# A change to a kernel

A Trainium2 kernel in raw Bass. Each change is traced through the code before it is run; then its result is given, and at the end why.

## The inputs

The reference program's inputs, by name, type and shape:

~~~text
x: float32 [32, 128, 2048]
cond_128: float32 [32, 128]
fside_S_0: float32 [128]
L0_cond_W0: float32 [128, 128]
L0_cond_b0: float32 [128]
L0_cond_W1: float32 [128, 128]
L0_cond_b1: float32 [128]
L0_cond_W2: float32 [128, 8]
L0_cond_b2: float32 [8]
L0_cond_weight: float32 [8, 128, 128, 1]
L0_cond_bias_k: float32 [8, 128]
L0_ffn_W: float32 [2048, 2048]
L0_ffn_bias: float32 [2048]
L0_ffn_A: float32 [16, 16, 2048]
L0_ffn_Bf: float32 [16, 2048, 16]
L0_ffn_coeffs: float32 [16]
L0_ffn_scales: float32 [16]
L1_cond_weight: float32 [128, 32, 9]
L1_cond_c_weight: float32 [128, 128]
L1_ffn_up: float32 [16, 128, 512]
L1_ffn_down: float32 [16, 512, 128]
L1_ffn_perm: int32 [2048]
~~~

## The kernel

This version passes the check below. Parts that the changes do not touch are left out, as marked.

~~~python
import concourse.bass as bass
from concourse import mybir
from contextlib import ExitStack
F32 = mybir.dt.float32
F32R = mybir.dt.float32r
I32 = mybir.dt.int32
ALU = mybir.AluOpType
ACT = mybir.ActivationFunctionType
AX = mybir.AxisListType
P = 128
NB, C, L = 32, 128, 2048
DC = L // P
HALF = L // 2
# ... lines 14 to 16 left out
G, GC, TAPS, S = 4, 32, 9, 4
Q = L // S
H, M = 16, 512
MC = M // P
RB = 512
BLOCKS = NB * C // RB
SB = RB // C
LEAD = 20
def wait(eng, sem, value):
    if isinstance(value, int) and value <= 0:
        return
    eng.wait_ge(sem, value)
def fp32(ap):
    return ap.bitcast(F32)
QUADS = 32
FINAL = QUADS // 2
EARLY = 16
# ... lines 34 to 47 stand in the diff
    def __init__(self, nc, ctx):
        def sb(name, shape, dt=F32):
# ... lines 50 to 53 left out
        self.u_s = sb("u_s", [P, L + 4])
        self.x1_s = sb("x1_s", [P, 2, HALF])
        self.cbias = sb("cbias", [P, G, NB])
        self.w_hi = [sb(f"w_hi{k}", [P, 4, 512], F32R) for k in range(7)]
        self.w_lo = [sb(f"w_lo{k}", [P, 4, 512], F32R) for k in range(7)]
        self.res_out = [sem(f"res_out{m}") for m in range(4)]
        self.cw_in, self.pad_ready = sem("cw_in"), sem("pad_ready")
        self.w_in = [sem(f"w_in{j}") for j in range(4)]
        self.wsplit_hi, self.wsplit_lo = sem("wsplit_hi"), sem("wsplit_lo")
# ... lines 63 to 76 left out
def moves(place, before=TILES):
    return sum(2 - resident(t) for t in range(before) if room(t) == place)
def sweep(q):
    return q // 8
def batch(q, j):
    return 4 * (q % 8) + j
def mix_slot(n):
    return ITEMS * (n // 8) + MIX_SLOT[n % 8]
def mixed_at(q, t):
    return [n for n in range(8 * FINAL, 8 * QUADS) if mix_slot(n) == ITEMS * q + t]
def biased_at(q, t, delay):
    return [n for n in range(8 * FINAL) if ITEMS * (n // 8) + BIAS_SLOT[n % 8] + delay == ITEMS * q + t]
def place_of(n):
    q, i = divmod(n, 8)
    if q < FINAL:
        return batch(q, i // 2), HALVES[sweep(q)][0], i % 2
    blk, p = PIECES[i]
    return batch(q, 2 * p + blk // 2), HALVES[sweep(q)][0], blk % 2
def layer0_block(nc, sh, x, x_t, cond_w, bias_k, cond_t, w0, b0, w1, b1, w2, b2, w_t, bias, lora_a, lora_b, coeffs, scales,
                 conv_w, ctx_w, fside, ident, up, down, aggw_d, weff_d, t_d, xb_d, x1_d):
    with ExitStack() as ctx:
# ... lines 98 to 102 left out
        tw_hi, tw_lo = sh.w_hi, sh.w_lo
# ... lines 104 to 129 left out
        ps_v = ctx.enter_context(nc.psum_tensor("ps_v", [P, 2, HALF], F32))
# ... lines 131 to 136 left out
        ps_h0, ps_h1 = ps_v[:, 0, 0:NB], ps_v[:, 0, P:P + NB]
        ps_lg, ps_b, ps_att = ps_v[0:NB, 1, 0:K], ps_v[:, 0, 0:NB], ps_v[:, 1, P:P + NB]
        ps_w = [ps_v[:, n // 2, n % 2 * 512:(n % 2 + 1) * 512] for n in range(4)]
# ... lines 140 to 142 left out
        bias_s = rs_s = x_n2[:, 0, :]
        res = [sh.u_s[:, 1028:1540], sh.u_s[:, 1540:2052], x_n2[:, 1, 0:512], x_n2[:, 1, 512:1024]]
# ... lines 145 to 148 left out
        ring_raw = [[raw[2 * p][:, 0:512], raw[2 * p][:, 512:1024], raw[2 * p][:, 0:512], s1[:, p, :],
                     raw[2 * p + 1][:, 0:512], raw[2 * p + 1][:, 512:1024], raw[2 * p][:, 512:1024]] for p in range(2)]
# ... lines 151 to 157 stand in the diff
        wt_moved = [sem(f"wt_moved{j}") for j in range(10)]
        mlp_mm, mlp_act, sm_step = sem("mlp_mm"), sem("mlp_act"), sem("sm_step")
# ... lines 160 to 163 left out
        t_ready, twhi_ready, twlo_ready = sem("t_ready"), sem("twhi_ready"), sem("twlo_ready")
        raw_in = [sem(f"raw_in{j}") for j in range(4)]
        agg_in, agghi_ready, agglo_ready = sem("agg_in"), sem("agghi_ready"), sem("agglo_ready")
        bias_in, sums_ready, rs_mm, rs_ready = sem("bias_in"), sem("sums_ready"), sem("rs_mm"), sem("rs_ready")
        res_in, res_set, e_ready, mixed = [sem(f"res_in{m}") for m in range(4)], sem("res_set"), sem("e_ready"), sem("mixed")
        vhi_ready, vlo_ready, mix_mm = sem("vhi_ready"), sem("vlo_ready"), sem("mix_mm")
        s_ready, hi_ready, lo_ready, item_mm = sem("s_ready"), sem("hi_ready"), sem("lo_ready"), sem("item_mm")
        u_read, y_read = [sem(f"u_read{p}") for p in range(2)], [sem(f"y_read{p}") for p in range(2)]
        r_in = [[sem(f"r_in{p}{blk}") for blk in range(4)] for p in range(2)]
        r_out = [[sem(f"r_out{p}{blk}") for blk in range(4)] for p in range(2)]
        tw_in = [sem(f"tw_in{j}") for j in range(2)]
        mix_in, mix_out = sem("mix_in"), sem("mix_out")
# ... lines 176 to 179 left out
        def room_free(eng, place, before=TILES):
# ... lines 181 to 187 left out
        def freed_chunks(q, t):
            n = 2 * (ITEMS * (q - QUADS + 1) + t - 6)
            return range(n, n + 2) if 0 <= n < EARLY else ()
        def piece(d, n):
            b, half, sub = place_of(n)
            return d[b, :, 2 * half + sub, :]
        def half_sum(q, p, blk):
            n = 8 * q + PIECES.index((blk, p))
            b, half = batch(q, 2 * p + blk // 2), HALVES[sweep(q)][0]
# ... lines 197 to 202 left out
        def mixes(q):
            return ((q % 8 - 1, 0), (q % 8 - 1, 1)) if 1 <= q % 8 <= 4 and q < 24 else ()
        def mix_count(q):
            return 8 * sweep(q) + 2 * (q % 8 - 1)
        def product_from(q, t, n):
            g = ITEMS * q + t + n
            return divmod(g, ITEMS) if 0 <= g < LAST else None
# ... lines 210 to 216 left out
        def sum_piece(eng, engine, q, c):
            n = mix_count(q) + c
            half = HALVES[sweep(q) + 1][0]
            total = sums[half].rearrange("p (b n) -> p b n", b=2)[:, :, c * 256:(c + 1) * 256]
            top, low = mix[:, 0:2, :], mix[:, 2:4, :]
            if q == 1:
                engine.tensor_tensor(total, top, low, ALU.add).then_inc(sums_ready, 1)
            else:
                eng.wait_ge(sums_ready, sums_count(n - 1))
                engine.tensor_tensor(total, total, top, ALU.add).then_inc(sums_ready, 1)
                eng.wait_ge(sums_ready, sums_count(n) - 1)
                engine.tensor_tensor(total, total, low, ALU.add).then_inc(sums_ready, 1)
        @block.sync
        def _(sp):
# ... lines 231 to 254 left out
            def load_bias(half):
                sp.dma_start(bias_s, bias.rearrange("(a n) -> a n", a=1)[:, half * HALF:(half + 1) * HALF]
                             .to_broadcast([P, HALF])).then_inc(bias_in, 16)
            def load_res(n):
# ... lines 259 to 263 left out
                wait(sp, sh.res_out[m], 16 * (n // 4))
                sp.dma_start(res[m], piece(x.rearrange("b c (s q) -> b c s q", s=S) if n < 8 * FINAL else xb_d, n)).then_inc(res_in[m], 16)
            def load_r(q, p, blk):
                v_room_free(sp, q, p, blk)
                sp.dma_start(r_s[p][blk], half_sum(q, p, blk)).then_inc(r_in[p][blk], 16)
            def load_mix(q, i, c):
                oh, dh = HALVES[sweep(q) + 1]
                n = mix_count(q) + c
                if n == 0:
                    for place in range(10):
                        sp.wait_ge(wt_moved[place], 16 * moves(place))
                    for j in range(2):
                        sp.wait_ge(aggw_out[j], 16 * 4)
                wait(sp, mix_out, 16 * n)
                for e in range(2):
# ... lines 279 to 284 stand in the diff
                    load_a(0)
                if n == 1:
# ... lines 287 to 298 left out
            def slot(q, t):
                if q == 8 and t == 3:
# ... lines 301 to 322 stand in the diff
                            sp.wait_ge(sh.res_out[m], 16 * 2 * 25)
# ... lines 324 to 331 stand in the diff
                c, j = t // 2, t // 2 % 2
                half = t % 2
                pe.wait_ge(alo_ready, c + 1)
                wait(pe, tile_sum, t - 1)
                for kc in range(KC):
                    if t < 2:
                        pe.wait_ge(blo_ready, 2 * half + kc + 1)
                    for w, b in ((a_hi, b_hi), (a_hi, b_lo), (a_lo, b_hi)):
                        for n in range(2):
                            at = half * HALF + n * 512
                            mm = nc.tensor.matmul(acc[t % 2][:, n * 512:(n + 1) * 512], w[j][:, kc, :],
                                                  b[:, kc, at:at + 512],
# ... lines 344 to 346 left out
            def mix_experts(half):
                for c in range(4):
                    wait(pe, aggw_ready, 4 * (half - 1) + c + 1)
                    here = slice(32 * c, 32 * (c + 1))
                    nc.tensor.matmul(ps_w[c], bd[here].rearrange("p b g -> p (b g)"),
                                     experts[here, half * 512:(half + 1) * 512], start=True, stop=True).then_inc(aggw_mm, 1)
            def product(q, t):
                g, k, p = ITEMS * q + t, t // 2, t % 2
                pe.wait_ge(lo_ready, g + 1)
                if q == 0 and p == 0:
                    pe.wait_ge(twlo_ready, 21 + {T_B11: 1, T_B21: 2, T_B22: 3, T_T3: 4, T_T1: 5, T_T2: 6, T_T4: 7}[k])
                    if k < 2:
                        pe.wait_ge(tile_sum, TILES - 1 + k)
                elif q % 8 == 0 and p == 0:
                    pe.wait_ge(twlo_ready, 28 + 4 * (7 * (q // 8 - 1) + k + 1))
# ... lines 362 to 368 left out
                for dc in range(4):
                    for n, (a, w) in enumerate(((hi, tw_hi), (hi, tw_lo), (lo, tw_hi))):
# ... lines 371 to 373 left out
            def mix_v(n):
                i = n - 8 * FINAL
                blk, p = PIECES[n % 8]
                j = 2 * p + blk // 2
                pe.wait_ge(vlo_ready, i + 1)
                wait(pe, mixed, i - 3)
                if n % 8 == 0:
# ... lines 381 to 387 stand in the diff
                                          stop=(a is agg_lo))
                mm.then_inc(mix_mm, 1)
# ... lines 390 to 396 stand in the diff
                mm.then_inc(rs_mm, 1)
            for t in range(TILES):
# ... lines 399 to 402 left out
                elif t == 1:
# ... lines 404 to 406 left out
                elif t == 2:
                    pe.wait_ge(mlp_act, 2)
                    nc.tensor.matmul(ps_lg, h1[:], w2_s[:], start=True, stop=True).then_inc(mlp_mm, 1)
                elif t == 4:
# ... lines 411 to 414 left out
                elif t == 6:
                    pe.wait_ge(sm_step, 8)
                    nc.tensor.matmul(ps_b, bk_s[:], bd[0:K, :, 0], start=True, stop=True).then_inc(mlp_mm, 1)
# ... lines 418 to 433 stand in the diff
                                                  ctx_w_s[:, g * GC:(g + 1) * GC], ctx_c_s, start=True, stop=True)
                    mm.then_inc(ctx_mm, 1)
                for n in mixed_at(q, t):
# ... lines 437 to 443 left out
        def v_ready(eng, n):
            q = n // 8
            blk, p = PIECES[n % 8]
            if blk in (R11, R12):
                eng.wait_ge(y_read[p], 3 * q + (1 if blk == R11 else 3))
            else:
                eng.wait_ge(u_read[p], 4 * q + (3 if blk == R22 else 4))
        @block.scalar
        def _(act):
# ... lines 453 to 480 left out
            def split(q, t):
                g, k, p = ITEMS * q + t, t // 2, t % 2
                source_ready(act, q, k, p)
                wait(act, item_mm, g - RING + 1)
                if 0 < g < RING:
                    act.wait_ge(tile_mm, TILES)
                nc.scalar.activation(ring_hi[g % RING][:].rearrange("p a n -> p (a n)"), ring_raw[p][k],
                                     ACT.Copy).then_inc(hi_ready, 1)
# ... lines 489 to 512 left out
            def store_mixed(n):
                act.wait_ge(aggw_mm, n + 1)
                wait(act, aggw_out[n % 2], 16 * (n // 2))
                nc.scalar.activation(aggw_stage[n % 2], ps_w[n % 4], ACT.Copy).then_inc(aggw_ready, 1)
                act.wait_ge(aggw_ready, n + 1)
                at = n % 4 * HALF + n // 4 * 512
                act.dma_start(aggw_d[:, at:at + 512], aggw_stage[n % 2]).then_inc(aggw_out[n % 2], 16)
            def store_r(q, p, blk):
                v_ready(act, 8 * q + PIECES.index((blk, p)))
                act.dma_start(half_sum(q, p, blk), r_s[p][blk]).then_inc(r_out[p][blk], 16)
            def split_agg(q):
                act.wait_ge(agg_in, 64 * (q - FINAL + 1))
                wait(act, mix_mm, 8 * (q - FINAL))
                nc.scalar.activation(agg_hi[:], agg[:], ACT.Copy).then_inc(agghi_ready, 1)
            def split_v(n):
                i = n - 8 * FINAL
                blk, p = PIECES[n % 8]
                v_ready(act, n)
                wait(act, mix_mm, i - 1)
                nc.scalar.activation(v_hi[n % 2][:], r_s[p][blk], ACT.Copy).then_inc(vhi_ready, 1)
# ... lines 533 to 536 left out
            def take_rows(half):
                act.wait_ge(rs_mm, half + 1)
                if half == 0:
                    act.wait_ge(res_set, 8 * FINAL)
                else:
                    act.wait_ge(e_ready, 64)
                nc.scalar.activation(rs_s, ps_v[:, 0, :], ACT.Copy).then_inc(rs_ready, 1)
            def add_bias_of_mix(n):
                b, half, sub = place_of(n)
                act.wait_ge(rs_ready, half + 1)
                act.wait_ge(res_set, n - 1)
                if n == 8 * FINAL:
                    act.wait_ge(mlp_act, 4)
                if n == 8 * 24:
                    act.wait_ge(mix_out, 16 * 24)
                nc.scalar.activation(e_room(n), rs_s[:, sub * 512:(sub + 1) * 512], ACT.Identity,
                                     scale=aggb_s[:, b:b + 1]).then_inc(e_ready, 1)
            def store_res(n):
                if n < 8 * FINAL:
                    act.wait_ge(res_set, n + 1)
                else:
                    act.wait_ge(mixed, n - 8 * FINAL + 1)
                act.dma_start(piece(xb_d if n < 8 * FINAL else x1_d, n), res[n % 4]).then_inc(sh.res_out[n % 4], 16)
            def load_tw(n, k):
                oh, dh = HALVES[n]
                act.wait_ge(item_mm, ITEMS * (8 * n - 1) + 2 * k + 2)
# ... lines 563 to 568 left out
                act.dma_start(fp32(tw_lo[k][:]), src).then_inc(tw_in[k % 2], 16)
            def split_tw(n, k):
                act.wait_ge(tw_in[k % 2], 16 * ((3 if k % 2 else 4) * (n - 1) + k // 2 + 1))
                nc.scalar.activation(tw_hi[k][:], fp32(tw_lo[k][:]), ACT.Copy).then_inc(twhi_ready, 1)
            def split_early(n):
                act.wait_ge(sh.w_in[n % 4], 16 * (n // 4 + 1))
                act.wait_ge(item_mm, ITEMS * (QUADS - 1) + 2 * (n // 4) + 2)
                nc.scalar.activation(tw_hi[n // 4][:, n % 4, :], w_stage[n % 5], ACT.Copy).then_inc(sh.wsplit_hi, 1)
            def store_mix(q, i, c):
# ... lines 578 to 616 stand in the diff
            for dst, src in ((b0_s, b0.rearrange("(p a) -> p a", a=1)), (w1_s, w1), (b1_s, b1.rearrange("(p a) -> p a", a=1)),
                             (w2_s, w2), (b2_s, b2.rearrange("(a k) -> a k", a=1).to_broadcast([NB, K])), (bk_s, bias_k)):
                pool.dma_start(dst[:], src).then_inc(mlp_in, 16)
            pool.dma_start(id_s[:], ident[0:NB, 0:NB]).then_inc(const_in, 16)
# ... lines 621 to 623 left out
            def make_t(i):
# ... lines 625 to 627 left out
                if i == 0:
                    nc.gpsimd.tensor_tensor(sums[0], b1, b2, ALU.add).then_inc(sums_ready, 1)
                else:
                    nc.gpsimd.tensor_tensor(sums[0], sums[0], b1, ALU.add).then_inc(sums_ready, 1)
                    pool.wait_ge(sums_ready, 2 * i + 1)
                    nc.gpsimd.tensor_tensor(sums[0], sums[0], b2, ALU.add).then_inc(sums_ready, 1)
                pool.wait_ge(sums_ready, 2 * i + 2)
                wait(pool, twlo_ready, 7 * i)
                nc.gpsimd.tensor_tensor(tmp[0], b22, b12, ALU.subtract).then_inc(t_ready, 1)
                pool.wait_ge(t_ready, 4 * i + 1)
                nc.gpsimd.tensor_tensor(b12, b12, b11, ALU.subtract).then_inc(t_ready, 1)
                pool.wait_ge(t_ready, 4 * i + 2)
                nc.gpsimd.tensor_tensor(tmp[1], b22, b12, ALU.subtract).then_inc(t_ready, 1)
                pool.wait_ge(t_ready, 4 * i + 3)
                pool.wait_ge(twlo_ready, 7 * i + 1)
                nc.gpsimd.tensor_tensor(b11, b21, tmp[1], ALU.subtract).then_inc(t_ready, 1)
            for i in range(4):
                make_t(i)
            def sum1(q, p):
                a21, a22 = raw[2 * p + 1][:, 0:512], raw[2 * p + 1][:, 512:1024]
                pool.wait_ge(raw_in[2 * p + 1], 16 * (q + 1))
                wait(pool, lo_ready, ITEMS * (q - 1) + 7 + p)
                if q == 0:
                    pool.wait_ge(tile_mm, TILES)
                nc.gpsimd.tensor_tensor(s1[:, p, :], a21, a22, ALU.add).then_inc(s_ready, 1)
            def sum3(q, p):
# ... lines 654 to 656 left out
                nc.gpsimd.tensor_tensor(a21, a11, a21, ALU.subtract).then_inc(s_ready, 1)
            def sum2(q, p):
                a11 = raw[2 * p][:, 0:512]
                pool.wait_ge(s_ready, 8 * q + 2 + p + 1)
                pool.wait_ge(lo_ready, ITEMS * q + p + 1)
                nc.gpsimd.tensor_tensor(a11, s1[:, p, :], a11, ALU.subtract).then_inc(s_ready, 1)
            def sum4(q, p):
                a12, s2 = raw[2 * p][:, 512:1024], raw[2 * p][:, 0:512]
# ... lines 665 to 675 stand in the diff
                pool.wait_ge(e_ready, n - 8 * FINAL + 1)
                nc.gpsimd.tensor_tensor(res[n % 4], res[n % 4], e, ALU.add).then_inc(res_set, 1)
# ... lines 678 to 685 stand in the diff
                pool.wait_ge(t_ready, 16 + 4 * n + 1)
                nc.gpsimd.tensor_tensor(b12, b22, b12, ALU.subtract).then_inc(t_ready, 1)
                pool.wait_ge(t_ready, 16 + 4 * n + 2)
                nc.gpsimd.tensor_tensor(b22, b22, b11, ALU.subtract).then_inc(t_ready, 1)
                pool.wait_ge(t_ready, 16 + 4 * n + 3)
                nc.gpsimd.tensor_tensor(b21, b21, b22, ALU.subtract).then_inc(t_ready, 1)
# ... lines 692 to 697 stand in the diff
                    for r in range(S):
                        pool.dma_start(fs_s[r * GC:(r + 1) * GC, :], fside).then_inc(ctx_in, 16)
                    pool.wait_ge(cw_zero, 1)
                    nc.gpsimd.memset(sh.u_s[:, 0:1], 0.0).then_inc(sh.pad_ready, 1)
                    nc.gpsimd.memset(sh.u_s[:, Q + 1:Q + 3], 0.0).then_inc(sh.pad_ready, 1)
                    nc.gpsimd.memset(sh.u_s[:, 2 * Q + 3:2 * Q + 4], 0.0).then_inc(sh.pad_ready, 1)
                    return
                s = part - 1
                for tau in (-1, 0, 1):
# ... lines 707 to 709 left out
                    dst = kern[s * GC:(s + 1) * GC, 0:CW].rearrange("p (g m) -> p g m", g=G)
# ... lines 711 to 723 stand in the diff
                        sum2(q, 1)
                    if t in (1, 2):
                        sum4(q, t - 1)
                if q + 1 < QUADS:
                    if t in (10, 11):
                        sum1(q + 1, t - 10)
                    if t in (12, 13):
# ... lines 731 to 747 stand in the diff
            dve.wait_ge(scale_in, 2 * 16)
# ... lines 749 to 755 left out
            def split_b(n):
                c, cols = pieces[n]
                dve.wait_ge(bhi_ready, n + 1)
                nc.vector.tensor_tensor(b_lo[:, c, cols], b_s[c][:, cols], fp32(b_hi[:, c, cols]),
                                        ALU.subtract).then_inc(blo_ready, 1)
            def split_a(c):
                dve.wait_ge(ahi_ready, c + 1)
                wait(dve, tile_mm, 2 * c - 2)
                nc.vector.tensor_tensor(a_lo[c % 2][:], a_s[c % 2][:], fp32(a_hi[c % 2][:]),
                                        ALU.subtract).then_inc(alo_ready, 1)
            def add(t):
                dve.wait_ge(tile_mm, t + 1)
                dve.wait_ge(wt_moved[room(t)], 16 * (moves(room(t), t) + 1))
                nc.vector.tensor_tensor(wt[room(t)], acc[t % 2], wt[room(t)], ALU.add).then_inc(tile_sum, 1)
# ... lines 770 to 796 left out
            def split(q, t):
                g, k, p = ITEMS * q + t, t // 2, t % 2
                dve.wait_ge(hi_ready, g + 1)
                wait(dve, item_mm, g - RING + 1)
                nc.vector.tensor_tensor(ring_lo[g % RING][:].rearrange("p a n -> p (a n)"), ring_raw[p][k],
                                        fp32(ring_hi[g % RING][:].rearrange("p a n -> p (a n)")),
                                        ALU.subtract).then_inc(lo_ready, 1)
# ... lines 804 to 831 left out
            def take(q, t):
                k, p = t // 2, t % 2
                blk = (R11, R11, R12, R22, R22, R21, R12)[k]
# ... lines 835 to 838 left out
                if k in (0, 2, 3, 5):
                    if q < FINAL:
# ... lines 841 to 843 left out
                        nc.vector.tensor_copy(r_s[p][blk], bank).then_inc(read, 1)
                        return
                    dve.wait_ge(r_in[p][blk], 16 * (q - FINAL + 1))
                elif k in (1, 6):
# ... lines 848 to 850 left out
                nc.vector.tensor_tensor(r_s[p][blk], bank, r_s[p][blk], ALU.add).then_inc(read, 1)
            def split_agg(q):
                dve.wait_ge(agghi_ready, q - FINAL + 1)
                wait(dve, mix_mm, 8 * (q - FINAL))
                nc.vector.tensor_tensor(agg_lo[:], agg[:], fp32(agg_hi[:]), ALU.subtract).then_inc(agglo_ready, 1)
            def split_v(n):
                i = n - 8 * FINAL
                blk, p = PIECES[n % 8]
                dve.wait_ge(vhi_ready, i + 1)
                wait(dve, mix_mm, i - 1)
                nc.vector.tensor_tensor(v_lo[n % 2][:], r_s[p][blk], fp32(v_hi[n % 2][:]), ALU.subtract).then_inc(vlo_ready, 1)
            def take_mixed(n):
                i = n - 8 * FINAL
                dve.wait_ge(mix_mm, i + 1)
                dve.wait_ge(res_set, n + 1)
                nc.vector.tensor_tensor(res[n % 4], ps_w[n % 4], res[n % 4], ALU.add).then_inc(mixed, 1)
            def split_tw(n, k, part):
# ... lines 868 to 898 stand in the diff
                        for part in range(2):
                            split_tw(n, at // 2, 2 * (at % 2) + part)
                if q == 26 and t == 6:
                    dve.wait_ge(ctx_mm, 1)
                    nc.vector.tensor_tensor(sh.cbias[:], ps_ctx.rearrange("p (g b) -> p g b", g=G),
                                            fs_s.unsqueeze(2).to_broadcast([P, G, NB]), ALU.add).then_inc(ctx_read, 1)
            quads(slot, -3)
def layer1_block(nc, sh, x1_d, up, down, perm, ident, z_d, y_d, out):
    with ExitStack() as ctx:
# ... lines 908 to 913 left out
        w_hi = sh.w_hi + [sb("w_hi7", [P, 4, 512], F32R)]
        w_lo = sh.w_lo + [sb("w_lo7", [P, 4, 512], F32R)]
        cw_hi, cw_lo = sb("cw_hi", [P, G * 3, P], F32R), sb("cw_lo", [P, G * 3, P], F32R)
# ... lines 917 to 934 left out
        small_in, w_in = sem("small_in"), sh.w_in
        wsplit_hi, wsplit_lo = sh.wsplit_hi, sh.wsplit_lo
# ... lines 937 to 956 left out
        stage = [sh.kern[:, j * M:(j + 1) * M] for j in range(4)]
# ... lines 958 to 962 left out
        CHUNKS = 2 * H
        def chunk(w, n):
            return w[n // 4][:, n % 4, :]
# ... lines 966 to 991 left out
        def lead(k):
            return isinstance(k, int) and k < 0
        def chunks_of(k, h):
            n = EARLY + 2 * (H * k + h + LEAD - 4)
            return range(n, n + 2) if EARLY <= n < CHUNKS else ()
# ... lines 997 to 1019 left out
        def ahead(k, h):
# ... lines 1021 to 1023 left out
        def scalar_copies(k, h, mc):
            return 2 * (H * k + h - (STEPS - LEAD + 1)) + mc // 2 + 1
# ... lines 1026 to 1028 left out
        def conv_unit(k, h):
            return H * k + h + LEAD, h % 2, SB * k + (h + LEAD) // G, h % G
        def final_unit(k, h):
            return H * (k - 1) + h, h % 2, SB * (k - 1) + h // 4, h % 4
        def before(k, h, n=1):
# ... lines 1034 to 1037 left out
        def _(sp):
            sp.dma_start(id_s[:], ident).then_inc(small_in, 16)
            sp.dma_start(idx[:], perm).then_inc(small_in, 16)
            def load_x1(k, h):
                u, _, b, g = conv_unit(k, h)
# ... lines 1043 to 1048 stand in the diff
                    scattered = 16 * (H // 2) * k
                    if not isinstance(k, int):
# ... lines 1051 to 1054 left out
                if isinstance(k, int) and v == 0:
# ... lines 1056 to 1061 left out
            def load_last_x1(c):
                sp.wait_ge(down_done, MC * (STEPS - H + 2 * c + 2))
                for n in range(4):
                    sp.dma_start(last_x1[c][:, n, :], x1_d[NB - SB + n, :, :, c * P:(c + 1) * P]).then_inc(last_x1_in[c], 16)
# ... lines 1066 to 1075 left out
            def store_z(k, h, parity):
                u = conv_unit(k, h)[0] - 2
                jb = (h + LEAD - 2) // G % SB
                ahead = (h + LEAD - 2) // G // SB
                if jb == 0:
                    wait(sp, tlo_ready, H * (k + ahead - 1))
                    sp.sem_inc(block_gathered, 1)
                sp.wait_ge(zt_ready, u + 1)
                for w in range(4):
                    sp.dma_start(z_d[(parity + ahead) % 2][w * 512:(w + 1) * 512, jb * C:(jb + 1) * C]
                                 .rearrange("(q r) n -> q r n", r=S), zt_of(*before(k, h, 2))[:, w, :, :]).then_inc(z_out[jb % 2], 16)
            def step(k, h, parity):
                u = H * k + h + LEAD
                if lead(k) and u < H - 2:
# ... lines 1090 to 1095 stand in the diff
                    load_x1(*after(*after(k, h)))
                if isinstance(k, int) and k == BLOCKS - 1 and h in (3, 5, 7, 9):
                    load_last_x1((h - 3) // 2)
                if final_exists(k, h, 0):
                    load_final(k, h, parity)
# ... lines 1101 to 1108 stand in the diff
            sp.wait_ge(o_out[1], 16 * ((STEPS - H) // 2))
        @block.gpsimd
        def _(pool):
            for j in (2, 3):
                nc.gpsimd.memset(xp[j][:, 0:1], 0.0).then_inc(sh.pad_ready, 1)
                nc.gpsimd.memset(xp[j][:, Q + 1:Q + 2], 0.0).then_inc(sh.pad_ready, 1)
            def gather(k, h, parity):
                s, j = H * k + h, h % 2
                if h == 0:
                    pool.wait_ge(z_out[0], 32 * SB * (k + 1))
                    pool.wait_ge(z_out[1], 32 * SB * (k + 1))
                wait(pool, tlo_ready, s - 1)
                pool.sem_inc(gather_clear, 1)
# ... lines 1122 to 1137 stand in the diff
                        pool.wait_ge(xlo_ready, H - 1)
                    if h < H - 2:
# ... lines 1140 to 1142 left out
                if isinstance(k, int) and H * k + h == STEPS - H - 1:
                    gather(k + 1, 2, 1 - parity)
                if ahead(k, h) and exists(k, h, 3):
# ... lines 1146 to 1160 left out
        def _(pe):
# ... lines 1162 to 1211 left out
            def step(k, h, parity):
# ... lines 1213 to 1218 left out
                if isinstance(k, int) and H * k + h == -1:
                    pe.wait_ge(wsplit_lo, G + CHUNKS)
                    pe.wait_ge(z_ready, LEAD)
# ... lines 1222 to 1240 left out
        def _(act):
            def split_kernel(g):
                here = slice(3 * g * P, 3 * (g + 1) * P)
                nc.scalar.activation(cw_hi[:].rearrange("p a b -> p (a b)")[:, here], cw_stage[:, here],
# ... lines 1245 to 1250 stand in the diff
                act.wait_ge(xp_in[xp_of(k, h)], 64 * xp_loads(k, h))
                if isinstance(k, int) and u == 2:
                    act.wait_ge(sh.pad_ready, 7)
                wait(act, conv_done, u - 1 if paired(k, h) else u)
                nc.scalar.activation(xp_pair[pair_of(k, h)][0], xp[xp_of(k, h)], ACT.Copy).then_inc(xhi_ready, 1)
            def split_t(k, h):
# ... lines 1257 to 1259 left out
                if isinstance(k, int) and s == STEPS - LEAD + 1:
# ... lines 1261 to 1264 left out
            act.wait_ge(sh.pad_ready, 3)
            split_x(-2, 2 * H - LEAD)
            for g in range(1, G):
# ... lines 1268 to 1314 left out
        def _(dve):
            def split_kernel(g):
                here = slice(3 * g * P, 3 * (g + 1) * P)
                dve.wait_ge(wsplit_hi, EARLY + g + 1)
# ... lines 1319 to 1328 stand in the diff
                wait(dve, conv_done, u - 1 if paired(k, h) else u)
                hi, lo = xp_pair[pair_of(k, h)]
                nc.vector.tensor_tensor(lo, xp[xp_of(k, h)], fp32(hi), ALU.subtract).then_inc(xlo_ready, 1)
            def split_t(k, h):
# ... lines 1333 to 1335 left out
                if isinstance(k, int) and s == STEPS - LEAD + 1:
                    dve.wait_ge(conv_done, STEPS)
                hi, lo = t_pair(k, h)
                nc.vector.tensor_tensor(lo, t_s[j], fp32(hi), ALU.subtract).then_inc(tlo_ready, 1)
            def take_z(k, h):
                u, j, b, g = conv_unit(k, h)
                dve.wait_ge(zt_done, u + 1)
                if g == 0:
                    q = (h + LEAD) // G
                    if isinstance(b, int) and b <= SB:
# ... lines 1346 to 1350 left out
            def take_final(k, h):
# ... lines 1352 to 1356 left out
                nc.vector.tensor_tensor(o_s[j].rearrange("p (q s) -> p q s", s=S),
                                        ps_f[:, 0, :].rearrange("p (q s) -> p q s", s=S),
                                        x1_s[j].rearrange("p s q -> p q s"), ALU.add).then_inc(o_ready, 1)
            split_kernel(0)
            split_x(-2, 2 * H - LEAD)
            for g in range(1, G):
                split_kernel(g)
            def split_g(k, h, mc):
# ... lines 1365 to 1375 left out
                nc.vector.tensor_tensor(g_lo[:, mc, :], g_s[:, mc, :], fp32(g_hi[:, mc, :]),
                                        ALU.subtract).then_inc(glo_ready, 1)
            def step(k, h, parity):
                if not lead(k) and exists(k, h, 1) and not early(*after(k, h)):
# ... lines 1380 to 1387 stand in the diff
                    take_final(*before(k, h))
                if not lead(k) and exists(k, h, LEAD + 1):
                    split_x(*after(k, h))
                if isinstance(k, int) and H * k + h == -1:
# ... lines 1392 to 1399 left out
            for v in range(H):
# ... lines 1401 to 1403 left out
                if v == 0:
                    for j in range(2):
                        dve.wait_ge(z_out[j], 64 * (NB // 2))
# ... lines 1407 to 1423 left out
        sh = Shared(nc, ctx)
# ... lines 1425 to 1472 left out
~~~

## The check

Each version is built for the chip and then run in the instruction-level simulator with its race detector on. The run must end, and the outputs must be finite and agree with the reference within bounds. A version can fail by a data race, a semaphore race, a deadlock, NaN or inf, wrong values, a read of memory that it has not written, or a refusal by the build. The simulator fills memory that was never written with NaN and refuses most reads of bytes that still belong to an earlier tile. The race detector takes semaphore waits and drains, with what follows from them, as order. Queue order serves between TensorE's matmuls and transposes, except in the row-tile case below; on another engine it does not order a compute instruction's write after an earlier compute instruction's read, whatever the distance. It also counts as data races, when nothing orders them, two engines on one PSUM bank and 32-partition quadrant, reads included; two matmuls from different row tiles of one tiling mode into one bank and quadrant; and two Pool instructions in which different Q7 cores both read or both write the same 16 partitions, the cores being counted from each operand's start partition. A wait on an engine's compute instruction covers its earlier compute instructions. Most reads of SBUF or PSUM bytes last written under another tensor's name are refused, padding included.

## Change 1, to the kernel above

~~~diff
--- before.py
+++ after.py
@@ -34,14 +34,14 @@
 ITEMS = 14
 RING = 4
 LAST = QUADS * ITEMS
-TRAIL = 8
+TRAIL = 9
 HALVES = ((0, 0), (1, 1), (0, 1), (1, 0))
 TILES = 32
 R11, R12, R21, R22 = range(4)
 T_B11, T_B21, T_T2, T_T1, T_T3, T_T4, T_B22 = range(7)
 PIECES = ((R11, 0), (R11, 1), (R22, 0), (R22, 1), (R21, 0), (R21, 1), (R12, 0), (R12, 1))
-MIX_SLOT = (6, 7, 12, 13, 14, 15, 16, 17)
-BIAS_SLOT = (5, 6, 8, 9, 10, 11, 13, 14)
+MIX_SLOT = (6, 8, 11, 12, 14, 15, 16, 18)
+BIAS_SLOT = (1, 2, 4, 6, 8, 9, 11, 13)
 def weight_chunk(up, down, n):
     return (up, down)[n % 2][:, n // 2, :]
 class Shared:
@@ -151,7 +151,7 @@
         w_stage = [s1[:, 0, :], s1[:, 1, :], agg[:].rearrange("p j o -> p (j o)"), raw[1][:, 0:512], raw[3][:, 0:512]]
         CW = G * 3 * P
         ctx_w_s, ctx_c_s, fs_s = kern[:, CW:CW + C], kern[:, CW + C:CW + C + NB], kern[:, CW + C + NB:CW + C + NB + G]
-        ps_ctx = ps_w[3][:, 0:G * NB]
+        ps_ctx = ps_w[2][:, 0:G * NB]
         scale_in, cond_in, mlp_in, const_in = (sem(n) for n in ("scale_in", "cond_in", "mlp_in", "const_in"))
         b_in = [sem(f"b_in{n}") for n in range(2 * KC)]
         a_in = [sem(f"a_in{j}") for j in range(2)]
@@ -279,6 +279,13 @@
                     dc = 8 * dh + i + 4 * e
                     sp.dma_start(mix[:, 2 * e:2 * e + 2, :], weff_d[oh, dc * P:(dc + 1) * P, :]
                                  .rearrange("p (b n) -> p b n", b=2)[:, :, c * 256:(c + 1) * 256]).then_inc(mix_in, 16)
+            def load_early(n):
+                if n == 2:
+                    sp.wait_ge(agglo_ready, QUADS - FINAL)
+                elif n < 5:
+                    sp.wait_ge(lo_ready, ITEMS * (QUADS - 1) + (7, 8, None, 9, 10)[n])
+                wait(sp, sh.wsplit_lo, n - 3)
+                sp.dma_start(w_stage[n % 5], weight_chunk(up, down, n)).then_inc(sh.w_in[n % 4], 16)
             for n, (c, cols) in enumerate(pieces):
                 sp.dma_start(b_s[c][:, cols], lora_b[c * P:(c + 1) * P, cols]).then_inc(b_in[n], 16)
                 if n == 0:
@@ -301,22 +308,25 @@
                     sp.wait_ge(res_set, 8 * q)
                     load_bias(1)
                 if FINAL <= q < QUADS:
-                    for start, blk in ((0, R22), (2, R12), (4, R21)):
-                        if t in (start, start + 1):
-                            load_r(q, t - start, blk)
-                if FINAL <= q + 1 < QUADS and t in (7, 8):
-                    load_r(q + 1, t - 7, R11)
+                    for blk, at in ((R22, (0, 1)), (R12, (2, 4)), (R21, (5, 6))):
+                        if t in at:
+                            load_r(q, at.index(t), blk)
+                if FINAL <= q + 1 < QUADS and t in (7, 9):
+                    load_r(q + 1, t // 9, R11)
                 if q + 1 < QUADS and 8 <= t < 12:
                     load_raw(q + 1, (1, 3, 0, 2)[t - 8])
                 if FINAL <= q + 1 < QUADS and t == 10:
                     load_agg(q + 1)
-                if mixes(q) and t in (0, 5):
-                    load_mix(q, *mixes(q)[t // 5])
+                if mixes(q) and t in (0, 7):
+                    load_mix(q, *mixes(q)[t // 7])
                 for n in biased_at(q, t, 0):
                     load_res(n)
                 for n in range(8 * FINAL, 8 * QUADS):
-                    if mix_slot(n - 4) + 4 == ITEMS * q + t:
+                    if mix_slot(n - 4) + 5 == ITEMS * q + t:
                         load_res(n)
+                for n in range(EARLY if q == QUADS - 1 else 0):
+                    if t == ((5, 5, 5, 6, 7)[n] if n < 5 else 7 + (n - 4) // 2):
+                        load_early(n)
                 if q == 25 and t in (10, 11):
                     if t == 10:
                         for m in range(4):
@@ -324,8 +334,6 @@
                         sp.wait_ge(sh.pad_ready, 3)
                     sh.load_group(sp, x1_d, sh.xp[t - 10], t - 10, 0, t - 10)
             quads(slot)
-            for m in range(4):
-                sp.wait_ge(sh.res_out[m], 16 * 2 * QUADS)
         @block.tensor
         def _(pe):
             def lora(t):
@@ -381,7 +389,7 @@
                     pe.wait_ge(agglo_ready, n // 8 - FINAL + 1)
                 if n % 64 == 0:
                     pe.wait_ge(rs_ready, n // 64 - 1)
-                if n == 8 * 26 + 3:
+                if n == 8 * 26 + 2:
                     pe.wait_ge(ctx_read, 1)
                 for a, v in ((agg_hi, v_hi), (agg_hi, v_lo), (agg_lo, v_hi)):
                     mm = nc.tensor.matmul(ps_w[n % 4], a[:, j, :], v[n % 2][:], start=(a is agg_hi and v is v_hi),
@@ -390,7 +398,7 @@
             def sum_rows(half):
                 pe.wait_ge(sums_ready, sums_count(23 if half else 15))
                 pe.wait_ge(aggw_ready, 8)
-                wait(pe, mixed, 64 * half)
+                wait(pe, mixed, 62 * half)
                 for n in range(2):
                     mm = nc.tensor.matmul(ps_w[n], ones[:].to_broadcast([P, P]), sums[half][:, n * 512:(n + 1) * 512],
                                           start=True, stop=True)
@@ -418,16 +426,16 @@
             def slot(q, t):
                 if q < QUADS:
                     product(q, t)
-                if q == 0 and t in (2, 7):
+                if q == 0 and t in (2, 5):
                     if t == 2:
                         pe.wait_ge(experts_in, 16)
                         pe.wait_ge(mlp_act, 4)
-                    mix_experts(t // 7)
+                    mix_experts(t // 5)
                 if q in (FINAL, FINAL + 8) and t == 5:
                     sum_rows(q // 8 - 2)
                 if q == 26 and t == 5:
                     pe.wait_ge(ctx_in, 16 * 6)
-                    pe.wait_ge(mixed, 8 * (q - FINAL))
+                    pe.wait_ge(mixed, 8 * (q - FINAL) - 1)
                     for g in range(G):
                         for r in range(S):
                             mm = nc.tensor.matmul(ps_ctx[r * GC:(r + 1) * GC, g * NB:(g + 1) * NB],
@@ -578,39 +586,40 @@
                 act.wait_ge(t_ready, 16 + 4 * (mix_count(q) + c + 1))
                 act.dma_start(t_d[sweep(q), i, :, :, c * 256:(c + 1) * 256], mix[:]).then_inc(mix_out, 16)
             def slot(q, t):
-                for at, blk in ((4, R11), (10, R22), (12, R21)):
-                    if 0 <= q < FINAL and t in (at, at + 1):
-                        store_r(q, t - at, blk)
-                if 0 <= q - 1 < FINAL and t in (0, 1):
-                    store_r(q - 1, t, R12)
-                if q == 0 and 3 <= t < 12 and t != 7:
-                    store_mixed(t - 3 if t < 7 else t - 4)
-                if mixes(q) and t in (4, 9):
-                    store_mix(q, *mixes(q)[t // 9])
-                if FINAL <= q < QUADS and t == 4:
-                    split_agg(q)
-                for n in range(8 * FINAL, 8 * QUADS):
-                    if mix_slot(n) + 3 == ITEMS * q + t:
-                        store_res(n)
-                for n in biased_at(q, t, 3):
-                    store_res(n)
+                ahead = product_from(q, t, 3)
+                if ahead and ahead != (0, 0):
+                    split(*ahead)
                 for n in mixed_at(*divmod(ITEMS * q + t + 1, ITEMS)):
                     split_v(n)
+                if q in (FINAL, FINAL + 8) and t == 6:
+                    take_rows(q // 8 - 2)
+                for n in mixed_at(q, t):
+                    add_bias_of_mix(n)
+                if FINAL <= q < QUADS and t == 5:
+                    split_agg(q)
+                for n in freed_chunks(q, t):
+                    split_early(n)
                 for n in range(1, 4):
                     at = ITEMS * (q - 8 * n + 1) + t
                     if 0 <= at - 3 < 14 and (at - 3) % 2 == 0:
                         load_tw(n, (at - 3) // 2)
                     if 0 <= at - 6 < 14 and (at - 6) % 2 == 0:
                         split_tw(n, (at - 6) // 2)
-                ahead = product_from(q, t, 3)
-                if ahead and ahead != (0, 0):
-                    split(*ahead)
-                if q in (FINAL, FINAL + 8) and t == 6:
-                    take_rows(q // 8 - 2)
-                for n in mixed_at(q, t):
-                    add_bias_of_mix(n)
-                for n in freed_chunks(q, t):
-                    split_early(n)
+                for at, blk in ((4, R11), (10, R22), (12, R21)):
+                    if 0 <= q < FINAL and t in (at, at + 1):
+                        store_r(q, t - at, blk)
+                if 0 <= q - 1 < FINAL and t in (0, 1):
+                    store_r(q - 1, t, R12)
+                for n in range(8 * FINAL, 8 * QUADS):
+                    if mix_slot(n) + 3 == ITEMS * q + t:
+                        store_res(n)
+                for n in biased_at(q, t, 4):
+                    store_res(n)
+                if q == 0 and t in (3, 4, 6, 7):
+                    for n in range(2):
+                        store_mixed(2 * (3, 4, 6, 7).index(t) + n)
+                if mixes(q) and t in (6, 12):
+                    store_mix(q, *mixes(q)[t // 12])
             quads(slot, -3)
         @block.gpsimd
         def _(pool):
@@ -665,11 +674,6 @@
                 pool.wait_ge(s_ready, 8 * q + 4 + p + 1)
                 pool.wait_ge(lo_ready, ITEMS * q + 2 + p + 1)
                 nc.gpsimd.tensor_tensor(a12, a12, s2, ALU.subtract).then_inc(s_ready, 1)
-            def add_bias(n):
-                sub = place_of(n)[2]
-                pool.wait_ge(res_in[n % 4], 16 * (n // 4 + 1))
-                pool.wait_ge(bias_in, 16 * (sweep(n // 8) + 1))
-                nc.gpsimd.tensor_tensor(res[n % 4], res[n % 4], bias_s[:, sub * 512:(sub + 1) * 512], ALU.add).then_inc(res_set, 1)
             def add_e(n):
                 e = sums[0][:, n % 2 * 512:(n % 2 + 1) * 512] if n < 8 * 24 else aggw_stage[n % 2]
                 pool.wait_ge(res_in[n % 4], 16 * (n // 4 + 1))
@@ -678,8 +682,9 @@
             def mix_piece(q, c):
                 n = mix_count(q) + c
                 pool.wait_ge(mix_in, 32 * (n + 1))
-                if q >= FINAL:
-                    sum_piece(pool, nc.gpsimd, q, c)
+                if n == 0:
+                    pool.wait_ge(twlo_ready, 28)
+                sum_piece(pool, nc.gpsimd, q, c)
                 pool.wait_ge(sums_ready, sums_count(n))
                 b11, b12, b21, b22 = (mix[:, m, :] for m in range(4))
                 nc.gpsimd.tensor_tensor(b11, b12, b11, ALU.subtract).then_inc(t_ready, 1)
@@ -692,6 +697,7 @@
             def prepare_layer1(part):
                 if part == 0:
                     pool.wait_ge(rs_mm, 2)
+                    pool.wait_ge(res_set, 8 * 24)
                     nc.gpsimd.memset(kern[:, 0:CW], 0.0).then_inc(cw_zero, 1)
                     pool.dma_start(ctx_w_s, ctx_w).then_inc(ctx_in, 16)
                     pool.dma_start(ctx_c_s, cond_t).then_inc(ctx_in, 16)
@@ -711,13 +717,10 @@
                     off = (tau + 1) * P + lo * GC
                     pool.dma_start(dst[:, :, off:off + n * GC],
                                    conv_w[:, :, kr * GC:(kr + n) * GC]).then_inc(sh.cw_in, 16)
-            def load_early(n):
-                if n == 2:
-                    pool.wait_ge(agglo_ready, QUADS - FINAL)
-                elif n < 5:
-                    pool.wait_ge(lo_ready, ITEMS * (QUADS - 1) + (7, 8, None, 9, 10)[n])
-                wait(pool, sh.wsplit_lo, n - 3)
-                pool.dma_start(w_stage[n % 5], weight_chunk(up, down, n)).then_inc(sh.w_in[n % 4], 16)
+            def split_early(n):
+                pool.wait_ge(sh.wsplit_hi, n + 1)
+                nc.gpsimd.tensor_tensor(tw_lo[n // 4][:, n % 4, :], w_stage[n % 5], fp32(tw_hi[n // 4][:, n % 4, :]),
+                                        ALU.subtract).then_inc(sh.wsplit_lo, 1)
             def slot(q, t):
                 if 0 <= q < QUADS:
                     if t == 0:
@@ -731,17 +734,14 @@
                         sum3(q + 1, t - 12)
                     if t == 13:
                         sum2(q + 1, 0)
-                if mixes(q) and t in (2, 7):
-                    mix_piece(q, t // 7)
-                for n in biased_at(q, t, 2):
-                    add_bias(n)
+                if mixes(q) and t in (2, 9):
+                    mix_piece(q, t // 9)
                 for n in mixed_at(*divmod(ITEMS * q + t - 1, ITEMS)):
                     add_e(n)
                 if 24 <= q < 29 and t == 7:
                     prepare_layer1(q - 24)
-                for n in range(EARLY if q == QUADS - 1 else 0):
-                    if t == ((5, 5, 5, 6, 7)[n] if n < 5 else 7 + (n - 4) // 2):
-                        load_early(n)
+                for n in freed_chunks(q, t):
+                    split_early(n)
             quads(slot, -4)
         @block.vector
         def _(dve):
@@ -868,31 +868,27 @@
                 dve.wait_ge(twhi_ready, 28 + 7 * (n - 1) + k + 1)
                 nc.vector.tensor_tensor(tw_lo[k][:, part, :], fp32(tw_lo[k][:, part, :]), fp32(tw_hi[k][:, part, :]),
                                         ALU.subtract).then_inc(twlo_ready, 1)
-            def split_early(n):
-                dve.wait_ge(sh.wsplit_hi, n + 1)
-                nc.vector.tensor_tensor(tw_lo[n // 4][:, n % 4, :], w_stage[n % 5], fp32(tw_hi[n // 4][:, n % 4, :]),
-                                        ALU.subtract).then_inc(sh.wsplit_lo, 1)
+            def add_bias(n):
+                sub = place_of(n)[2]
+                dve.wait_ge(res_in[n % 4], 16 * (n // 4 + 1))
+                dve.wait_ge(bias_in, 16 * (sweep(n // 8) + 1))
+                nc.vector.tensor_tensor(res[n % 4], res[n % 4], bias_s[:, sub * 512:(sub + 1) * 512], ALU.add).then_inc(res_set, 1)
             def slot(q, t):
                 done = product_from(q, t, -1)
                 if done:
                     take(*done)
-                if FINAL <= q < QUADS and t == 4:
-                    split_agg(q)
-                for n in mixed_at(*divmod(ITEMS * q + t + 1, ITEMS)):
-                    split_v(n)
                 ahead = product_from(q, t, 3)
                 if ahead and ahead != (0, 0):
                     split(*ahead)
-                if q < FINAL and mixes(q) and t in (2, 7):
-                    dve.wait_ge(mix_in, 32 * (mix_count(q) + t // 7 + 1))
-                    if q == 1 and t == 2:
-                        dve.wait_ge(twlo_ready, 28)
-                    sum_piece(dve, nc.vector, q, t // 7)
+                for n in mixed_at(*divmod(ITEMS * q + t + 1, ITEMS)):
+                    split_v(n)
+                if FINAL <= q < QUADS and t == 5:
+                    split_agg(q)
+                for n in biased_at(q, t, 3):
+                    add_bias(n)
                 for n in range(8 * FINAL, 8 * QUADS):
                     if mix_slot(n) + 2 == ITEMS * q + t:
                         take_mixed(n)
-                for n in freed_chunks(q, t):
-                    split_early(n)
                 for n in range(1, 4):
                     at = ITEMS * (q - 8 * n + 1) + t - 7
                     if 0 <= at < 14:
@@ -1043,6 +1039,9 @@
                 wait(sp, xlo_ready, u - 3 if isinstance(u, int) and u < H + 2 else u - 1)
                 j = xp_of(k, h)
                 sh.load_group(sp, x1_d, xp[j], j, b, g)
+            def load_weights(n):
+                sp.wait_ge(wsplit_lo, G + max(n - 3, EARLY))
+                sp.dma_start(stage[n % 4], weight_chunk(up, down, n)).then_inc(w_in[n % 4], 16)
             def load_final(k, h, parity):
                 v, j, b, c = final_unit(k, h)
                 if h == 0:
@@ -1090,6 +1089,13 @@
                     load_x1(*after(*after(*after(*after(k, h)))))
                 elif lead(k) and u >= H:
                     load_x1(*after(*after(k, h)))
+                if lead(k):
+                    for n in chunks_of(k, h):
+                        if n + 4 < CHUNKS:
+                            load_weights(n + 4)
+                if isinstance(k, int) and H * k + h == 0:
+                    for m in range(4):
+                        sp.wait_ge(sh.res_out[m], 16 * 2 * QUADS)
                 if exists(k, h, LEAD - 2) and (h + LEAD - 2) % G == G - 1:
                     store_z(k, h, parity)
                 if not lead(k) and exists(k, h, LEAD + 2):
@@ -1101,8 +1107,12 @@
                 if final_exists(k, h, 2):
                     store_out(*before(k, h, 2))
             sp.wait_ge(sh.pad_ready, 7)
+            load_x1(-2, 2 * H - LEAD + 3)
+            for m in range(2):
+                sp.wait_ge(sh.res_out[m], 16 * 2 * QUADS)
             load_x1(-2, 2 * H - LEAD + 2)
-            load_x1(-2, 2 * H - LEAD + 3)
+            for n in range(EARLY, EARLY + 4):
+                load_weights(n)
             drive(sp, step)
             finish()
             sp.wait_ge(o_out[0], 16 * ((STEPS - H) // 2))
@@ -1122,16 +1132,14 @@
                 nc.gpsimd.indirect_dma_start(
                     out=t_s[j], out_offset=None, in_=z_d[parity],
                     in_offset=bass.IndirectOffsetOnAxis(ap=idx[:, h:h + 1], axis=0)).then_inc(t_in[j], 16)
-            def load_weights(n):
-                pool.wait_ge(wsplit_lo, G + max(n - 3, EARLY))
-                pool.dma_start(stage[n % 4], weight_chunk(up, down, n)).then_inc(w_in[n % 4], 16)
-            for n in range(EARLY, EARLY + 4):
-                load_weights(n)
+            def split_weights(n):
+                pool.wait_ge(wsplit_hi, G + n + 1)
+                nc.gpsimd.tensor_tensor(chunk(w_lo, n), stage[n % 4], fp32(chunk(w_hi, n)),
+                                        ALU.subtract).then_inc(wsplit_lo, 1)
             def step(k, h, parity):
                 if lead(k):
                     for n in chunks_of(k, h):
-                        if n + 4 < CHUNKS:
-                            load_weights(n + 4)
+                        split_weights(n)
                 if exists(k, h, 2) and not ahead(k, h):
                     if isinstance(k, int) and H * k + h == -2:
                         pool.wait_ge(small_in, 32)
@@ -1245,6 +1253,9 @@
                                      ACT.Copy).then_inc(wsplit_hi, 1)
             def split_weights(n):
                 act.wait_ge(w_in[n % 4], 16 * (n // 4 + 1))
+                if n == CHUNKS - 4:
+                    for m in (2, 3):
+                        act.wait_ge(sh.res_out[m], 16 * 2 * QUADS)
                 nc.scalar.activation(chunk(w_hi, n), stage[n % 4], ACT.Copy).then_inc(wsplit_hi, 1)
             def split_x(k, h):
                 u, j, _, _ = conv_unit(k, h)
@@ -1319,10 +1330,6 @@
                 nc.vector.tensor_tensor(cw_lo[:].rearrange("p a b -> p (a b)")[:, here], cw_stage[:, here],
                                         fp32(cw_hi[:].rearrange("p a b -> p (a b)")[:, here]),
                                         ALU.subtract).then_inc(wsplit_lo, 1)
-            def split_weights(n):
-                dve.wait_ge(wsplit_hi, G + n + 1)
-                nc.vector.tensor_tensor(chunk(w_lo, n), stage[n % 4], fp32(chunk(w_hi, n)),
-                                        ALU.subtract).then_inc(wsplit_lo, 1)
             def split_x(k, h):
                 u, j, _, _ = conv_unit(k, h)
                 dve.wait_ge(xhi_ready, u + 1)
@@ -1380,8 +1387,6 @@
                     split_t(*after(k, h))
                 if lead(k):
                     split_x(*after(k, h))
-                    for n in chunks_of(k, h):
-                        split_weights(n)
                 if exists(k, h, LEAD - 1):
                     take_z(*before(k, h))
                 if final_exists(k, h, 1):
~~~

### Trace

1. Hunks in order.
- Constants: `TRAIL` 8 to 9, `MIX_SLOT`, `BIAS_SLOT`.
- `ps_ctx` moves from `ps_w[3]` to `ps_w[2]`.
- SP gains `load_early`. The `load_r`, `load_mix` and `load_res` slots shift, and layer 0's closing `res_out` waits go.
- PE: `ctx_read` wait at 8*26+2, `mixed` 62*half, `mix_experts` at t=5, `mixed` 8*10-1.
- ACT: `slot` is reordered and its stores go last.
- Pool: gets every `sum_piece` and `split_early`, loses `add_bias`, gains a `res_set` wait.
- DVE: gets `add_bias`, loses `sum_piece` and `split_early`.
- Layer 1: SP gets `load_weights` and `res_out` waits, Pool gets `split_weights`, ACT waits `res_out` 2, 3 at chunk 28, DVE loses `split_weights`.

2. Do the mix slots still follow their sources? The final R11 takes come at slots 3, 4 and splits at 5, 7. R22 takes come at 9, 10 and splits at 10, 11. R21 takes come at 11, 12 and splits at 13, 14. R12 takes come at 13, 14 and splits at 15, 17. Reloads: R11 at 7, 9; R22 at 14, 15; R12 at 16, 18; R21 at 19, 20. Each follows its split. The body of `v_room_free` is left out.

3. `res` rotation. Load 128 is at 14*15+14+5, so (16,5); store 124 is at (15,12). Load 131 is at (16,9); store 127 is at (16,3). Load 132 is at 11; store 128 is at 9. Load 135 is at 17 and `add_e(135)` at 19. In the first half, load 68 is at (8,8) and store 64 at (8,5). `load_bias(1)` at (8,3) waits `res_set` 64, whose last increment is DVE slot 14*7+13+3, (8,2). No cycle.

4. `res_set` now has two incrementing engines. Can an `add_e` increment count before the 128th bias one? `add_e(128)` waits `e_ready` 1, from `add_bias_of_mix(128)`, which waits `rs_ready` 1, from `take_rows(0)`, which has `act.wait_ge(res_set, 8 * FINAL)`. That chain closes it.

5. PSUM. `sum_rows(1)` writes `ps_w[0]` and `ps_w[1]`; their last readers are i=60 and 61, covered by `mixed` 62. mix_v(191) is at (24,4), before the sum at (24,5), and uses bank 3. For `ps_ctx` in `ps_w[2]`, the last reader is i=78, covered by `mixed` 79. The next writer, n=210 at (26,11), waits `ctx_read`. Closed by `if n == 8 * 26 + 2`.

6. Start of layer 0. `mix_experts(0)` at t=2 gives four banks, emptied by `store_mixed` 0 to 3 at slots 3, 4. `mix_experts(1)` at t=5 waits `aggw_ready` 1 to 4, and stores 4 to 7 come at 6, 7. For the mix pieces, load 0, Pool 2, store 6, load 7, Pool 9, store 12 is a forward chain. Pool's sum at q=1 takes over `twlo_ready` 28 through `if n == 0`. Its later overwrite of `mix` waits `sums_ready`.

7. `load_early` left the Pool queue. Stage 0 is `s1[:, 0]`: `lo_ready` 434+7 covers item t=6, and item t=4, whose source is `sum2`. Stage 3 is `raw[1]`, item 8, 434+9. Stage 2 waits `agglo_ready` 16, raised at (31,5). For n=5, `wsplit_lo` 2 comes from Pool at (31,6) and the load is at t=7. For n=15 the load is at 12 and the split at 13. Overwriting `tw_lo` follows `item_mm` through `wsplit_hi`.

8. `wsplit_lo` is now raised by Pool (16), DVE (4), then Pool. SP's waits up to 12 finish before ACT's chunk 15, hence before `split_kernel`, which waits `wsplit_hi` 17. The `load_weights` wait for 16..19 is 20, which is every increment possible by then. `split_weights(16)` needs `wsplit_hi` 21, behind the load. Kernel readiness on PE is in left-out lines, though DVE issues `split_kernel` before the matching `split_x`. Pool's float32r subtraction has the operand form DVE used; the Trainium skill does not say more about that.

9. Removed wait. `sp.wait_ge(sh.res_out[m], 16 * 2 * QUADS)` for four m required all 64 stores of each slot to complete. `store_res(252)` reads `res[0] = sh.u_s[:, 1028:1540]` and `store_res(253)` reads `res[1] = sh.u_s[:, 1540:2052]`. They are issued at slots (32,4) and (32,5). No later `load_res` waits for them.

10. Which layer 1 accesses touch those bytes? SP's new prologue waits `sh.res_out` 0 and 1 directly before `load_x1(-2, 2 * H - LEAD + 2)`, unit 2. Is that wait for DRAM data? Unit 2 belongs to batch 0. Its last pieces are n=192 and n=198, and `16 * 2 * 25` (50 stores per slot, n<200) was already waited at (25,10). So the wait guards SBUF. `res[0]` and `res[1]` lie only in `u_s`. The layer 0 pads at 0, 513:515 and 1027 mark two 514-wide tiles in `u_s[0:1028]`; a third, 1028:1542, covers all of `res[0]` and two columns of `res[1]`, matching `for m in range(2)`. The allocation of `xp[2]` is left out, so the overlap is an inference.

11. Who writes `xp[2]` first? Pool's layer 1 opens with `nc.gpsimd.memset(xp[j][:, 0:1], 0.0)` and `[:, Q + 1:Q + 2]` for j=2, 3, with no wait in front. On that layout these are columns 1028 and 1541. SP has `sp.wait_ge(sh.pad_ready, 7)` before its `res_out` waits, so the memsets come earlier than the completion check. Does Pool learn of store completion otherwise? Its last layer 0 waits are `e_ready`, `res_in` and `wsplit_hi`; none covers `res_out[0]` or `[1]` at 1024. A boundary between blocks is not a wait on these stores' semaphores, while the Trainium skill puts DMA completion only in the full semaphore count. The old closing SP wait supplied it.

12. Remaining: chunk 28 waits `res_out` 2, 3 before writing `w_hi7`, consistent with `x_n2` memory reused by layer 1. Its `w_lo7` write follows through `wsplit_hi`. Other layer 1 tensors over `x_n2` cannot be checked.

13. Schedules, banks and counts close. The weak place is the removed completion wait: the Pool pad memset of `xp[2]` against the DMA stores still reading `res[0]` and `res[1]`. A write beside an unordered DMA read would be reported as a data race before any value is compared. The unseen address of `xp[2]` and the block boundary leave real room for a pass.

Verdict before the run: it fails with a data race (chance of passing: 42 in 100).

### Result

The version failed with a data race.

~~~text
RaceCondition: Single-core race (core 0)
WRITE(u_s) without proper synchronization with prior op READ(u_s) that updates res_out0 to 1024, but this WRITE only waited on res_out0 >= 1008. The prior op is SDMA packets on HWDGE queue of Activation (qActDynamicHW) engines 0,1,2,3,4,5,6,7,8,9,10,11,12,13,14,15 (#461 on engine 0).
Prior Instruction I-12192 : ACT DMACopy wait:S[mixed]>=125 out=[dt.float32@x1_d_set+7603200:[[2048, 128], [1, 512]]] in=[dt.float32@u_s_set+1028:[[2052, 128], [1, 512]]] queue=qActDynamicHW mode=Copy oob_is_err=True cce_op=AluOpType.bypass single_packet=False ant_dge_precooked=True  update:S[res_out0]+=16
Current Instruction I-20194 :  PL Memset out=[dt.float32@u_s_set+1028:[[2052, 128], [1, 1]]] mode=Const constant=0  update:S[pad_ready]++1
~~~

## Trying a fix

Step 11 found it: Pool's layer 1 memset I-20194 writes column 1028 of `u_s`, which `store_res(252)` (I-12192, `res[0]`) reads. Known completion stops at `res_out0` 1008, not 1024. Pool needs the full counts of slots 0 and 1 first, because column 1541 likely meets `res[1]`.

~~~diff
--- before.py
+++ after.py
@@ -1120,4 +1120,6 @@
         @block.gpsimd
         def _(pool):
+            for m in range(2):
+                pool.wait_ge(sh.res_out[m], 16 * 2 * QUADS)
             for j in (2, 3):
                 nc.gpsimd.memset(xp[j][:, 0:1], 0.0).then_inc(sh.pad_ready, 1)
~~~

Each slot gets 64 stores of 16, so 1024 is the final count, and ACT has both last stores in its layer 0 stream, which depends on nothing from layer 1. Neither deadlock nor a later increment is expected. SP loads already had their wait. The main risk is a second fault: layer 1 tensors placed over `x_n2` while `res[2]` or `res[3]` is still being stored, since their addresses are left out. Chance of passing: 74 in 100.

The patched version passed the check.

The pass confirms that the message's race is gone. Without the waits, nothing keeps a chip from meeting it; the patched version was not run on one. They order more than the fault needs: `xp[3]`'s memsets now follow the stores too, so SP's unit 3 load, behind `pad_ready` 7, loses its overlap with them. "SP loads already had their wait" is false for that load, which precedes SP's `res_out` waits. Column 1541 follows from the start at 1028 if `xp[2]` is a plain slice of `u_s`; its allocation is left out, and that column was not tested alone.

## Why change 1 failed

The deciding rule is in the message, and the Trainium skill's DMA page agrees: a DMA's data is settled only at the full completion semaphore. In the passing kernel, layer 0's closing `sp.wait_ge(sh.res_out[m], 16 * 2 * QUADS)` held the end of the block until every store had landed.

On a chip the store could read a zero in column 1028 and put it into `x1_d`; that corruption was not run.

The trace in hindsight. The forecast before the first run was right, by the real cause. Step 11 decided it, resting on steps 9 and 10.

Step 9 has false slots: "issued at slots (32,4) and (32,5)". 434 + 14 + 3 = 451 and 434 + 15 + 3 = 452 give (32,3) and (32,4). The finding does not depend on them.

The message settles step 10's inference, since `xp[2]` starts at column 1028, and the doubt about the block boundary. Store 253 against the pad at column 1541 is likely a second race, not run. Step 12 and part of step 8 rested on left-out lines.

To carry over. When a closing wait on DMA stores is moved into the next block, list every engine whose first writes there reuse the stored buffer, pad memsets included, and check that each one is ordered behind the full semaphore count before writing, by its own wait or through another engine that has waited.
